# A change to a kernel

A Trainium2 kernel in Tile. Each change is traced through the code before it is run; then its result is given, and at the end why.

## The inputs

From the reference program:

~~~python
kernel_name = 'mk_xattn_ffn_d1_seqx_r2_b9cb98'
~~~

The reference program's inputs, by name, type and shape:

~~~text
x: float32 [16, 512, 512]
ctx_1024: float32 [16, 120, 512]
L0_xattn_Wq: float32 [512, 512]
L0_xattn_Wk: float32 [512, 512]
L0_xattn_Wv: float32 [512, 512]
L0_xattn_Wo: float32 [512, 512]
L0_ffn_w_gate: float32 [1536, 512]
L0_ffn_w_up: float32 [1536, 512]
L0_ffn_w_down: float32 [512, 1536]
~~~

## The kernel

This version passes the check below. Parts that the changes do not touch are left out, as marked.

~~~python
import math
from contextlib import ExitStack
import concourse.bass as bass
import concourse.tile as tile
from concourse import bass_isa, mybir
from concourse.bass import ts
from concourse._compat import with_exitstack
F32 = mybir.dt.float32
F32R = mybir.dt.float32r
I32 = mybir.dt.int32
I16 = mybir.dt.int16
U16 = mybir.dt.uint16
# ... lines 13 to 15 left out
AX = mybir.AxisListType
PSUM = bass.MemoryType.PSUM
DRAM = bass.MemoryType.DRAM
P = 128
# ... lines 20 to 52 left out
):
    nc = tc.nc
    B, S, D = x.shape
    SK = cx.shape[1]
    FF = w_gate.shape[0]
    ND = D // P
    NF = FF // P
    NQ = S // P
    NG = NH // HG
    BC = 4
# ... lines 63 to 65 left out
    const = ctx.enter_context(tc.tile_pool(name="const", bufs=1))
# ... lines 67 to 73 left out
    max_x = const.tile([P, B * NQ], F32, name="max_x")
# ... lines 75 to 93 left out
    class WeightBlock:
# ... lines 95 to 97 left out
        def load(self):
            self.wt = self.pool.tile(
                [P, self.I], F32, tag=f"raw_{self.tag}", name=f"wt_{self.nm}", bufs=1
            )
            nc.sync.dma_start(self.wt, self.w[ts(self.o, P), :])
        def quantize(self):
            pool, I, tag, nm = self.pool, self.I, self.tag, self.nm
            nb = I // WBLOCK
            wb = self.wt.rearrange("p (n k) -> p n k", k=WBLOCK)
            s = pool.tile([P, nb], F32, tag=f"s_{tag}", name=f"ws_{nm}", bufs=1)
            nc.vector.tensor_reduce(s, wb, AX.X, ALU.max, apply_absolute_value=True)
            nc.vector.tensor_scalar(s, s, 1.0 / 7.0, SCALE_MIN, ALU.mult, ALU.max)
            r = pool.tile([P, nb], F32, tag=f"r_{tag}", name=f"wr_{nm}", bufs=1)
            nc.vector.reciprocal(r, s)
            q = pool.tile([P, I], I16, tag=f"q_{tag}", name=f"wq_{nm}", bufs=1)
            qb = q.rearrange("p (n k) -> p n k", k=WBLOCK)
            nc.vector.tensor_tensor(
                qb, wb, r.unsqueeze(2).to_broadcast([P, nb, WBLOCK]), ALU.mult
            )
            nc.vector.tensor_scalar(q, q, 7.0, -8.0, ALU.min, ALU.max)
            nc.vector.tensor_tensor(
                wb, qb, s.unsqueeze(2).to_broadcast([P, nb, WBLOCK]), ALU.mult
            )
        def turn(self, c):
            tp = self.bank(f"tp_{self.nm}_{c}")
            for i in range(4):
                nc.tensor.transpose(tp[:, ts(i, P)], self.wt[:, ts(4 * c + i, P)], ident)
            def rest():
                hf = self.wt[:, ts(c, 512)]
                hi = hf.bitcast(I32)
                lo, mix = (
                    self.pool.tile([P, 512], F32, tag=f"rot_{k}", name=f"w{k}_{self.nm}_{c}", bufs=2)
                    for k in "ta"
                )
                nc.vector.tensor_scalar(hi, tp.bitcast(I32), HI_BITS, None, ALU.bitwise_and)
                nc.vector.tensor_tensor(lo, tp, hf, ALU.subtract)
                nc.scalar.mul(lo, lo, SPLIT)
                nc.gpsimd.tensor_tensor(mix, lo, hf, ALU.subtract)
                for k, t in enumerate((mix, lo, hf)):
                    self.keep(c, k, t)
            return rest
    with ExitStack() as at:
        wpool = at.enter_context(tc.tile_pool(name="at_w", bufs=1))
        p2 = at.enter_context(tc.tile_pool(name="at_2", bufs=2))
        at.enter_context(tc.manual_schedule(engines={ENG.PE, ENG.DVE, ENG.Activation}))
# ... lines 143 to 151 left out
        def transposed(src, rows, dst, nm):
            n = src.shape[1] // P
            tp = bank(f"tp_{nm}").rearrange("p (n r) -> p n r", r=P)
            for i in range(n):
                nc.tensor.transpose(tp[:, i, :rows], src[:, ts(i, P)], ident[:rows, :rows])
            nc.scalar.copy(dst, tp[:, :n, :rows])
# ... lines 158 to 170 left out
        class Keys:
            def __init__(self, c):
                self.c = c
                self.cT = p2.tile([P, ND, SKC], F32, tag="cT", name=f"cT_{c}", bufs=1)
                self.vt = p2.tile([SK, BC, D], F32, tag="vt", name=f"vt_{c}")
                self.kT = p2.tile([P, NG, BC, P], F32, tag="kT", name=f"kT_{c}")
                if c == 0:
                    self.ct = p2.tile([SK, BC, D], F32, tag="vt", name="ct_0")
                    for i in range(BC):
                        nc.sync.dma_start(self.ct[:, i, :], cx[i])
                self.parts = [
                    (f, i) for f in (self.context, self.value, self.key) for i in range(BC)
                ]
            def go_on(self, n):
                for _ in range(n):
                    if self.parts:
                        f, i = self.parts.pop(0)
                        f(i)
            def context(self, i):
                if self.c == 0:
                    ct = self.ct[:, i, :]
                else:
                    ct = p2.tile([SK, D], F32, tag="ct", name=f"ct_{self.c}_{i}")
                    nc.sync.dma_start(ct, cx[self.c * BC + i])
                transposed(ct, SK, self.cT[:, :, ts(i, SK)], f"c_{self.c}_{i}")
            def value(self, i):
                ps = bank(f"vp_{self.c}_{i}")
                for d in range(ND):
                    nc.tensor.matmul(
                        ps[:SK], lhsT=self.cT[:, d, ts(i, SK)], rhs=wv_sb[:, d, :],
# ... lines 201 to 203 left out
            def key(self, g):
                ps = bank(f"kp_{self.c}_{g}")[:, :SKC]
                for d in range(ND):
                    nc.tensor.matmul(
                        ps, lhsT=wk_sb[:, d, ts(g, P)], rhs=self.cT[:, d, :],
                        start=(d == 0), stop=(d == ND - 1),
                    )
                bc = lambda t: t.unsqueeze(1).to_broadcast([P, BC, SK])
                rotate(self.kT[:, g, :, :SK], ps, bc(cos_k), bc(sin_k), f"k_{self.c}_{g}")
                nc.gpsimd.tensor_copy(self.kT[:, g, :, SK:], self.kT[:, g, :, : P - SK])
        class Element:
            def __init__(self, b):
                self.b = b
                self.xt = p2.tile([P, NQ, D], F32, tag="xt", name=f"xt_{b}", bufs=4)
                nc.sync.dma_start(self.xt, x[b].rearrange("(q p) d -> p q d", p=P))
# ... lines 219 to 236 stand in the diff
                for d in range(ND):
                    nc.tensor.matmul(
                        ps, lhsT=wq_sb[:, d, ts(g, P)], rhs=self.xnT[:, d, :],
                        start=(d == 0), stop=(d == ND - 1),
                    )
                def rest():
                    qT = p2.tile([P, S], F32, tag="qT", name=f"qT_{nm}", bufs=5)
                    rotate(qT, ps, cos_q, sin_q, f"q_{nm}")
                    self.qs.append(qT)
                return rest
# ... lines 247 to 250 left out
            def scores(self, g, kT):
                b, qT = self.b, self.qs[g]
                self.st = [
                    ps_st.tile([P, 2, S], F32, tag="st", name=f"st_{b}_{g}_{i}") for i in range(2)
                ]
                for h in range(HG):
                    nc.tensor.matmul(
                        self.st[h // 2][:, h % 2, :], lhsT=kT[ts(h, DK), g, b % BC, :],
                        rhs=qT[ts(h, DK), :], start=True, stop=True, skip_group_check=True,
                    )
                self.mt = mts[(b * NG + g) % 2]
                for i in range(2):
                    nc.vector.tensor_reduce(
                        self.mt[:, 2 * i : 2 * i + 2, :NB],
                        self.st[i].rearrange("p h (c j) -> p h c j", j=DK),
                        AX.X, ALU.max, apply_transpose=True,
                    )
            def maxima(self, g):
                nm = f"{self.b}_{g}"
                tp = bank(f"tm_{nm}")[:, :P]
                nc.tensor.transpose(tp, self.mt.rearrange("p h c -> p (h c)"), ident)
                mx = p2.tile([P, DK], F32, tag="mx", name=f"mx_{nm}")
                nc.vector.tensor_reduce(
                    mx, tp.rearrange("p (a i) -> p i a", i=DK), AX.X, ALU.max
                )
                t = p2.tile([P, NB, DK], F32, tag="nm", name=f"nm_{nm}", bufs=1)
                nc.vector.tensor_tensor(
                    t, mx.unsqueeze(1).to_broadcast([P, NB, DK]),
                    nrow[:, :NB].unsqueeze(2).to_broadcast([P, NB, DK]), ALU.mult,
                )
                self.nm = t.rearrange("p c i -> p (c i)")
            def exponentials(self, g):
                for h in range(HG):
                    nc.tensor.matmul(
                        self.st[h // 2][:, h % 2, :], lhsT=ones[ts(h, DK), :],
                        rhs=self.nm[ts(h, DK), :],
                        start=False, stop=True, skip_group_check=True,
                    )
                self.e[g] = []
                for i in range(2):
                    e = p2.tile([SK, 2, S], F32, tag="e", name=f"e_{self.b}_{g}_{i}", bufs=4)
                    nc.scalar.activation(e, self.st[i][:SK], AF.Exp)
                    self.e[g].append(e)
            def values(self, g, vt):
                b, e = self.b, self.e.pop(g)
                pv = bank(f"pv_{b}_{g}")
                for h in range(HG):
                    nc.tensor.matmul(
                        pv[ts(h, DK), :], lhsT=vt[:, b % BC, ts(g * HG + h, DK)],
                        rhs=e[h // 2][:, h % 2, :], start=True, stop=True,
                    )
                for h in range(HG):
                    nc.tensor.matmul(
                        self.sm[ts(h, DK), :], lhsT=sel[:SK, g, :], rhs=e[h // 2][:, h % 2, :],
# ... lines 305 to 311 left out
            def divide(self, g, part=slice(0, S)):
                n = part.stop - part.start
                ps = bank(f"rp_{self.b}_{g}_{part.start}")[:, :n]
# ... lines 315 to 319 left out
            def output(self, q):
                ps = bank(f"op_{self.b}_{q}")
                for g in range(NG):
                    nc.tensor.matmul(
                        ps, lhsT=self.ao[:, g, ts(q, P)], rhs=wo_sb[:, g, :],
                        start=(g == 0), stop=(g == NG - 1),
                    )
                def rest():
                    b, x1 = self.b, self.xt[:, q, :]
                    nc.vector.tensor_tensor(x1, ps, x1, ALU.add)
                    row_stats(p2, x1, ln_mv[:, b, q, :], f"f_{b}_{q}")
                return rest
            def inverse(self, q=slice(0, NQ)):
                b = self.b
                inverse_std(p2, ln_mv[:, b, q, 1], ln_rstd[:, b, q], f"f_{b}_{q.start}")
# ... lines 335 to 350 stand in the diff
        el = {0: Element(0)}
        wk_sb = load_weight(wk, "wk_sb")
        cos_q = wpool.tile([P, S], F32, name="cos_q")
# ... lines 354 to 357 left out
        el[1] = Element(1)
# ... lines 359 to 364 left out
        nc.vector.tensor_reduce(sign, swap, AX.X, ALU.add, negate=True)
# ... lines 366 to 369 left out
        nc.vector.tensor_reduce(
            row, ident.rearrange("p (h r) -> p r h", r=DK), AX.X, ALU.add
# ... lines 372 to 380 left out
        for h in range(HG):
            nc.vector.memset(rep[ts(h, DK), :, ts(h, DK)], 1.0)
# ... lines 383 to 394 left out
        def gate_weight(o):
            return WeightBlock(
                p2, bank, w_gate, o, lambda c, k, t: nc.sync.dma_start(wg_d[:, o, k, :], t), "wg"
            )
        first = [ahead.tile([P, 2, D], F32, tag="a", name=f"first_{i}") for i in range(2)]
        def first_tokens(q):
            t = first[q // 2][:, q % 2, :]
            nc.sync.dma_start(t, x1_d[0][q])
            nc.gpsimd.tensor_scalar(
                t, t, ln_mv[:, 0, q, 0:1], ln_rstd[:, 0, q : q + 1], ALU.subtract, ALU.mult
            )
            transposed(t, P, t.rearrange("p (d t) -> p d t", t=P), f"first_{q}")
        for q in range(NQ):
            el[0].stats(q)
# ... lines 409 to 462 stand in the diff
                    for i in range(NG):
                        old.divide(i)
# ... lines 465 to 491 stand in the diff
        last.reciprocals(halves[0])
        for g in range(NG):
            last.divide(g, halves[0])
# ... lines 495 to 500 stand in the diff
        for q in range(NQ):
            rest()
            last.inverse(slice(q, q + 1))
# ... lines 504 to 512 stand in the diff
    ff = ctx.enter_context(tc.tile_pool(name="ff", bufs=1))
    ps_tp = ctx.enter_context(tc.tile_pool(name="psf_tp", bufs=2, space=PSUM))
    max_g = small.tile([P, NCH], F32, name="max_g")
# ... lines 516 to 519 left out
    size = dict(apply_absolute_value=True)
    def bank(nm):
        return ps_tp.tile([P, 512], F32, tag="tp", name=nm)
    def over_all(parts, nm):
        n = len(parts)
        m = small.tile([P, n], F32, name=f"part_{nm}")
        for i, t in enumerate(parts):
            nc.vector.tensor_reduce(m[:, i : i + 1], t, AX.X, ALU.max)
        line = bank(f"line_{nm}")
        nc.tensor.transpose(line[:n, :P], m, ident)
        m1 = small.tile([n, 1], F32, name=f"one_{nm}")
        nc.vector.tensor_reduce(m1, line[:n, :P], AX.X, ALU.max)
# ... lines 532 to 545 left out
    class Pieces:
        def __init__(self, pool, tag, shape, bufs, nm):
            self.mix, self.lo, self.hi = (
                pool.tile(shape, F32R, tag=f"{tag}{k}", name=f"{tag}{k}_{nm}", bufs=bufs)
                for k in ("m", "l", "h")
            )
        def all(self):
# ... lines 553 to 564 stand in the diff
        nc.vector.tensor_tensor(
            as_runs(p.lo, q), q, as_runs(p.hi, q).bitcast(F32), ALU.subtract
        )
        nc.vector.scalar_tensor_tensor(
# ... lines 569 to 573 left out
    def sums(ps, j, n, ks, lhs, rhs):
        for k in ks:
# ... lines 576 to 582 left out
    halves = lambda t: t.rearrange("p f (h t) -> p h f t", t=H)
    part = lambda t, b, f: t[b, :, :, 2 * f : 2 * f + 2, :]
    with ExitStack() as gu:
# ... lines 586 to 589 left out
        class Tokens:
            def __init__(self, b, nm):
                self.b, self.nm, self.p = b, f"{nm}_{b}", []
                self.q = xpool.tile([P, NQ, ND, P], I16, tag="xq", name=f"xq_{self.nm}", bufs=2)
            def high(self, engine=nc.vector):
                d = len(self.p)
                self.p.append(Pieces(xpool, "x", [P, S], 8, f"{self.nm}_{d}"))
                split_high(self.p[d], self.q[:, :, d, :], engine)
            def low(self):
                d = len(self.p) - 1
                split_low(self.p[d], self.q[:, :, d, :])
            def split(self):
                self.high()
                self.low()
        class Chunk:
            def __init__(self, w, x, b, f):
                self.w, self.x, self.b, self.f = w, x, b, f
                self.nm = f"{w.nm}_{b}_{f}"
            def begin(self):
                self.ps = ps_mm.tile([P, 2, S], F32, tag="mm", name=f"mm_{self.nm}")
                lhs = lambda j, d: self.w.made[2 * self.f + j][0][:, ts(d, P)]
# ... lines 611 to 615 left out
                        )
            def divide(self):
                nc.scalar.mul(self.ps, self.ps, MIXED)
            def rest(self):
# ... lines 620 to 626 stand in the diff
                self.t = xpool.tile([P, 2, 2, H], F32, tag="t", name=f"t_{self.nm}", bufs=4)
                nc.scalar.copy(self.t, halves(self.ps))
                nc.sync.dma_start(part(dst, self.b, self.f), self.t)
            def largest(self, maxes, **how):
                i = self.b * N2 + self.f
                nc.vector.tensor_reduce(maxes[:, i : i + 1], self.t, AX.XYZ, ALU.max, **how)
        wprep = tc.tile_pool(name="ff_wp", bufs=1)
        wp = wprep.__enter__()
# ... lines 635 to 641 stand in the diff
        for i, t in enumerate(first):
            nc.vector.tensor_scalar(
                xs[0].q[:, 2 * i : 2 * i + 2], t.rearrange("p q (d t) -> p q d t", t=P),
                r_x, None, ALU.mult,
            )
        def load(b):
            xs[b] = Tokens(b, "g")
            xs[b].x1 = wp.tile([P, NQ, D], F32, tag="x1t", name=f"x1t_{b}", bufs=1)
            nc.sync.dma_start(xs[b].x1, x1_d[b].rearrange("q p d -> p q d"))
        def normalize(b):
            for q in range(NQ):
                nc.gpsimd.tensor_scalar(
                    xs[b].x1[:, q, :], xs[b].x1[:, q, :],
                    ln_mv[:, b, q, 0:1], ln_rstd[:, b, q : q + 1], ALU.subtract, ALU.mult,
                )
        def quantize(b):
            xi = wp.tile([P, NQ * D], I16, tag="xi", name=f"xi_{b}")
            nc.scalar.activation(
                xi, xs[b].x1.rearrange("p q d -> p (q d)"), AF.Copy, scale=r_x
            )
            nc.sync.dma_start_transpose(xs[b].q.rearrange("p q d t -> p (q d) t"), xi)
            nc.sync.dma_start(xq_d[b], xs[b].q)
        def up_weight(o):
            keep = lambda c, k, t: nc.sync.dma_start(wu_d[:, o, k, :], t)
            w = WeightBlock(wp, bank, w_up, o, keep, "wu")
            rest = []
            return [
                w.load, w.quantize, lambda: rest.append(w.turn(0)), lambda: rest.pop()()
            ]
        def down_weight(o):
            keep = lambda c, k, t: nc.sync.dma_start(
                wd_d[:, 4 * c : 4 * c + 4, k, ts(o, P)], t.rearrange("p (i q) -> p i q", q=P)
            )
            w = WeightBlock(wp, bank, w_down, o, keep, "wd")
            rest = []
            def turn(c):
                if rest:
                    rest.pop()()
                if c < NF // 4:
                    rest.append(w.turn(c))
            return [w.load, w.quantize, *(lambda c=c: turn(c) for c in range(NF // 4 + 1))]
        for d in range(ND):
            xs[0].high(nc.vector if d < 2 else nc.gpsimd)
# ... lines 685 to 691 stand in the diff
        chunks = [Chunk(wg, b, b, f) for b in range(B) for f in range(N2)]
        chunks += [Chunk(wu, b, b, f) for b in order for f in range(N2)]
        xu = {}
        turns = []
        def tokens_of(i):
            b = chunks[i].b
            return xs[b] if i < NCH or b in order[:2] else xu[b]
        def step(i, before=None, middle=None, after=None):
            nxt = chunks[i + 1] if i + 1 < len(chunks) else None
            if nxt:
                nxt.x = tokens_of(i + 1)
                nxt.begin()
# ... lines 704 to 707 left out
            if nxt:
                nxt.divide()
            if middle:
                middle()
            chunks[i].rest()
            if after:
                after()
        chunks[0].x = xs[0]
# ... lines 716 to 718 left out
        for b in range(B):
            for f in range(N2):
                i = b * N2 + f
                def middle():
                    if f == (0 if b else 2) and b + 1 < B:
                        quantize(b + 1)
                def after():
                    if i > 0:
                        chunks[i - 1].largest(max_g, **size)
# ... lines 728 to 734 stand in the diff
                        normalize(b + 2)
                    if f == 0 and 1 <= b <= NF:
                        ups.extend(up_weight(b - 1))
                    if f == 3 and b % 3 == 2 and b < NF:
                        downs.extend(down_weight(b // 3))
                    for jobs in (downs, ups):
# ... lines 741 to 747 stand in the diff
        by_half = rows.rearrange("p (b h f) -> p b h f", b=B, h=2)
        ap = gu.enter_context(tc.tile_pool(name="ff_act", bufs=2))
        class Gate:
            def __init__(self, g, n, nm):
                self.g, self.n, self.nm = g, n, nm
            def sigmoid(self):
                self.q = ap.tile([P, self.n], I16, tag=f"gq{self.n}", name=f"gq_{self.nm}")
# ... lines 755 to 768 left out
        def gate_load(k):
            if k < NCH:
                c = gate_order[k]
                gt = ap.tile([P, 2, 2, H], F32, tag="gt", name=f"gt_{k}", bufs=6)
                nc.sync.dma_start(gt, part(g_d, c.b, c.f))
                gates[k] = Gate(flat(gt), 2 * S, f"{k}")
                gates[k].tile = gt
# ... lines 776 to 779 left out
        def gate_product(k):
            c, g = gate_order[k], gates[k]
            g.po = ap.tile([P, 2, 2, H], F32, tag="po", name=f"po_{k}")
            nc.gpsimd.tensor_tensor(flat(g.po), flat(g.tile), flat(c.t), ALU.mult)
        def gate_rows(k):
            c = gate_order[k]
            nc.vector.tensor_reduce(
                by_half[:, c.b, :, c.f], gates.pop(k).po, AX.XY, ALU.max, **size
            )
        sig, lag = [], 2
        for k in range(NCH):
            if k in (NCH - 5, NCH - 2):
                lag -= 1
                sig.append([k - lag - 1, k - lag])
            else:
                sig.append([k - lag] if k >= lag else [])
        times = [[]] + sig
        sig.append([])
# ... lines 798 to 806 left out
        R = 2 * H
        NR = NF * S // R
        multiplied, reduced = [], []
        for k in range(NCH):
# ... lines 811 to 814 left out
                    gates[j].sigmoid()
            def middle():
                for j in sig[k]:
# ... lines 818 to 824 stand in the diff
                    b = order[n + 2]
# ... lines 826 to 832 stand in the diff
            for j in times[k]:
                gate_times(j)
            while multiplied:
                gate_rows(multiplied.pop(0))
            step(i, before, middle, None)
            for j in times[k]:
                gate_product(j)
                multiplied.append(j)
            if k == 0:
                chunks[NCH - 1].largest(max_g, **size)
                chunks[NCH - 1].largest(top_g)
            else:
                chunks[i - 1].largest(max_u, **size)
# ... lines 846 to 849 left out
            if k == 3:
# ... lines 851 to 854 left out
                top.times()
                scales_of_p()
                low = small.tile([P, 1], F32, name="low")
# ... lines 858 to 871 stand in the diff
        while len(multiplied) > 1:
            gate_rows(multiplied.pop(0))
        chunks[-1].largest(max_u, **size)
        m_u = over_all([max_u], "u")
        gate_rows(multiplied.pop(0))
        best = small.tile([P, 8], F32, name="best")
        nc.vector.max(best, rows)
        at = small.tile([P, 8], mybir.dt.uint32, name="at")
        nc.vector.max_index(at, best, rows)
        here = small.tile([P, 1], F32, name="here")
        nc.vector.tensor_copy(here, at[:, 0:1])
        elem = small.tile([P, 1], I32, name="elem")
        nc.vector.tensor_scalar(
            elem, here, -(NR - 1) / 2.0, 1.0 / NR, ALU.add, ALU.mult
        )
        nc.vector.scalar_tensor_tensor(
            out=here, in0=elem, scalar=float((P - 1) * NR), in1=here, op0=ALU.mult, op1=ALU.add
        )
        row = small.tile([P, 1], mybir.dt.uint32, name="row")
        nc.vector.tensor_tensor(row, here, first_row, ALU.add)
        got = []
        for k, src in (("p", p_d), ("u", u_d)):
            t = small.tile([P, R], F32, name=f"row_{k}")
            nc.gpsimd.indirect_dma_start(
                out=t, out_offset=None,
                in_=src.rearrange("b p h (k f) t -> (b p h k) (f t)", f=2),
                in_offset=bass.IndirectOffsetOnAxis(ap=row[:, 0:1], axis=0),
            )
            got.append(t)
        s_u, r_u = scale_of(m_u, s_xw, "u")
        nc.vector.tensor_tensor(r_u, r_u, s_xw, ALU.mult)
    with ExitStack() as dn:
        dp = dn.enter_context(tc.tile_pool(name="dn", bufs=2))
# ... lines 905 to 910 left out
        def scales_of_o():
            nc.vector.tensor_tensor(s_pu, s_p, s_u, ALU.mult)
            s, r = scale_of(m_o, s_pu, "o")
            nc.vector.tensor_tensor(r_o, r, s_pu, ALU.mult)
            nc.vector.tensor_scalar(s_ow, s, WHOLE, None, ALU.mult)
        def quantized(t, r, n, k, nm):
            q = dp.tile([P, n], I16, tag=f"{k}q", name=f"{k}q_{nm}", bufs=3)
            nc.scalar.activation(q, t, AF.Copy, scale=r)
            return q
        def largest_product(pq, uq, n, out, nm):
            po = ahead.tile([P, n], F32, tag="a", name=f"po_{nm}")
            nc.vector.tensor_tensor(po, pq, uq, ALU.mult)
            nc.vector.tensor_reduce(out, po, AX.X, ALU.max, **size)
        units = [(b, h) for b in range(B) for h in range(2)]
        def factors(b, h, f):
            out = []
            for k, src in (("p", p_d), ("u", u_d)):
                out.append(dp.tile([P, 4 * H], F32, tag=k, name=f"{k}_{b}_{h}_{f}", bufs=2))
                nc.sync.dma_start(
                    out[-1], src[b, :, h, f : f + 4, :].rearrange("p f t -> p (f t)")
                )
            return out
        class Unit:
            def __init__(self, b, h):
                self.b, self.h, self.nm = b, h, f"d_{b}_{h}"
                self.q, self.o = {}, {}
            def tiles(self):
                self.p = [Pieces(dp, "o", [P, 2, H], 12, f"{self.nm}_{i}") for i in range(NF // 2)]
                self.ps = [
                    ps_d.tile([P, D], F32, tag="dn", name=f"dn_{self.nm}_{j}") for j in range(2)
                ]
            def fetch(self, g):
                self.q[g] = factors(self.b, self.h, 4 * g)
            def cast(self, g):
                p, u = self.q[g]
                nm = f"{self.nm}_{g}"
                self.q[g] = [
                    quantized(t, r, 4 * H, k, nm) for t, r, k in ((p, r_p, "p"), (u, r_u, "u"))
                ]
            def product(self, g):
                oq = dp.tile([P, 4, H], I16, tag="oq", name=f"oq_{self.nm}_{g}", bufs=3)
                pq, uq = self.q.pop(g)
                nc.vector.scalar_tensor_tensor(
                    out=oq.rearrange("p f t -> p (f t)"), in0=pq, scalar=r_o, in1=uq,
                    op0=ALU.mult, op1=ALU.mult,
                )
                self.o[g] = oq
            def high(self, g, engine):
                for j in range(2):
                    split_high(
                        self.p[2 * g + j], self.o[g][:, 2 * j : 2 * j + 2, :], engine
                    )
            def low(self, g):
                for j in range(2):
                    split_low(self.p[2 * g + j], self.o[g][:, 2 * j : 2 * j + 2, :])
            def matmuls(self, j, k, f):
                nc.tensor.matmul(
                    self.ps[j], lhsT=self.p[f // 2].all()[k][:, f % 2, ts(j, P)],
                    rhs=wd.made[f][k], start=(k == 0 and f == 0),
                    stop=(k != 1 and f == NF - 1), skip_group_check=True,
                )
            def sums(self, j, ks):
                for k in ks:
                    for f in range(NF):
# ... lines 975 to 977 left out
            def load(self):
                self.x1 = ahead.tile([P, 2, D], F32, tag="a", name=f"x1_{self.nm}")
                nc.sync.dma_start(
                    self.x1,
                    x1_d[self.b][2 * self.h : 2 * self.h + 2].rearrange("q p d -> p q d"),
                )
            def finish(self):
# ... lines 985 to 989 left out
                nc.sync.dma_start(
                    out[self.b, ts(self.h, H), :].rearrange("(q p) d -> p q d", p=P), self.x1,
                )
        us = [Unit(b, h) for b, h in units]
        def first_pieces():
            u = us[0]
# ... lines 996 to 1002 stand in the diff
            if n == 0:
                for f in range(NF):
                    for j in range(2):
                        u.matmuls(j, 0, f)
# ... lines 1007 to 1013 stand in the diff
                nxt.high(0, nc.gpsimd)
            u.divide(0)
            if n > 0:
                u.sums(1, (0,))
            if nxt:
                nxt.cast(1)
                nxt.product(1)
                nxt.high(1, nc.gpsimd)
            u.divide(1)
            u.sums(0, (1, 2))
            if n > 0:
                us[n - 1].finish()
            if nxt:
                nxt.cast(2)
                nxt.low(0)
                nxt.product(2)
                nxt.high(2, nc.gpsimd)
            u.sums(1, (1, 2))
            if nxt:
                nxt.low(1)
                nxt.low(2)
        def first_unit():
            scales_of_o()
            first_pieces()
            unit(0)
# ... lines 1039 to 1044 stand in the diff
                u.tiles()
            pq, uq = (quantized(t, r, R, k, "best") for t, r, k in zip(got, (r_p, r_u), "pu"))
            m2 = small.tile([P, 2], F32, name="m2")
            largest_product(pq, uq, R, m2[:, 0:1], "best")
            nc.vector.tensor_scalar(m2[:, 1:2], best[:, 1:2], r_u, r_p, ALU.mult, ALU.mult)
            nc.vector.tensor_scalar(m2[:, 1:2], m2[:, 1:2], OVER, OVER_ALL, ALU.mult, ALU.add)
# ... lines 1051 to 1061 stand in the diff
            for i, unit_f in enumerate(every):
                p, _ = factors(*unit_f)
                nc.vector.tensor_reduce(max_p[:, i : i + 1], p, AX.X, ALU.max, **size)
            nc.vector.tensor_copy(m_p, over_all([max_p], "all_p"))
            scales_of_p()
            max_o = small.tile([P, len(every)], F32, name="max_o")
            for i, unit_f in enumerate(every):
                nm = f"all_{i}"
                q = [
                    quantized(t, r, 4 * H, k, nm)
                    for t, r, k in zip(factors(*unit_f), (r_p, r_u), "pu")
                ]
                largest_product(*q, 4 * H, max_o[:, i : i + 1], nm)
            nc.vector.tensor_copy(m_o, over_all([max_o], "all_o"))
            for g in range(3):
                us[0].fetch(g)
                us[0].cast(g)
            first_unit()
        with tc.manual_schedule(engines=engines):
            us[0].load()
            for n in range(1, len(us)):
                if n + 1 < len(us):
                    us[n + 1].tiles()
                us[n].load()
                unit(n)
            us[-1].finish()
# ... lines 1088 to 1104 left out
def kernel(**inputs):
# ... lines 1106 to 1114 left out
    for name, a in given.items():
        a = _np.ascontiguousarray(a)
        arrays[f"in_{name}_dram"] = a
        args.append(nc.dram_tensor(f"in_{name}_dram", a.shape, _mybir.dt.from_np(a.dtype), kind="ExternalInput").ap())
    for i, (shape, dtype) in enumerate(_OUTS):
        dt = _mybir.dt.from_np(_np.dtype(dtype))
        args.append(nc.dram_tensor(f"out_{i}_dram", shape, dt, kind="ExternalOutput").ap())
# ... lines 1122 to 1126 left out
~~~

## The check

Each version is built for the chip and then run in the instruction-level simulator with its race detector on. The run must end, and the outputs must be finite and agree with the reference within bounds. A version can fail by a data race, a semaphore race, a deadlock, NaN or inf, wrong values, a read of memory that it has not written, or a refusal by the build. The simulator fills memory that was never written with NaN and refuses most reads of bytes that still belong to an earlier tile. Tile gives a tile its slot at its first write; tiles of one tag take their slots in the order in which the code first writes them, while other ready work may be reordered; a deadlock over slots is found when the kernel is built. The race detector takes semaphore waits and drains, with what follows from them, as order. Queue order serves between TensorE's matmuls and transposes, except in the row-tile case below; on another engine it does not order a compute instruction's write after an earlier compute instruction's read, whatever the distance. It also counts as data races, when nothing orders them, two engines on one PSUM bank and 32-partition quadrant, reads included; two matmuls from different row tiles of one tiling mode into one bank and quadrant; and two Pool instructions in which different Q7 cores both read or both write the same 16 partitions, the cores being counted from each operand's start partition. A wait on an engine's compute instruction covers its earlier compute instructions. Most reads of SBUF or PSUM bytes last written under another tensor's name are refused, padding included.

## Change 1, to the kernel above

~~~diff
--- before.py
+++ after.py
@@ -219,18 +219,20 @@
                 self.mv = p2.tile([P, NQ, 2], F32, tag="mv", name=f"mv_{b}")
                 self.rstd = p2.tile([P, NQ], F32, tag="rstd", name=f"rstd_{b}")
                 self.xnT = p2.tile([P, ND, S], F32, tag="xnT", name=f"xnT_{b}")
-                self.qs = []
+                self.qs, self.xn = [], {}
             def stats(self, q):
                 row_stats(p2, self.xt[:, q, :], self.mv[:, q, :], f"a_{self.b}_{q}")
                 if q == NQ - 1:
                     inverse_std(p2, self.mv[:, :, 1], self.rstd, f"a_{self.b}")
-            def turn(self, q, engine=nc.gpsimd):
+            def normalize(self, q, engine=nc.gpsimd):
                 xn = p2.tile([P, D], F32, tag="xn", name=f"xn_{self.b}_{q}", bufs=3)
                 engine.tensor_scalar(
                     xn, self.xt[:, q, :], self.mv[:, q, 0:1], self.rstd[:, q : q + 1],
                     ALU.subtract, ALU.mult,
                 )
-                transposed(xn, P, self.xnT[:, :, ts(q, P)], f"x_{self.b}_{q}")
+                self.xn[q] = xn
+            def turn(self, q):
+                transposed(self.xn.pop(q), P, self.xnT[:, :, ts(q, P)], f"x_{self.b}_{q}")
             def query(self, g):
                 nm = f"{self.b}_{g}"
                 ps = bank(f"qp_{nm}")
@@ -335,16 +337,19 @@
             def end(self):
                 b = self.b
                 nc.sync.dma_start(x1_d[b].rearrange("q p d -> p q d"), self.xt)
-            def largest(self, q, engine=nc.gpsimd):
+            def end_normalize(self, q, engine=nc.gpsimd):
                 b = self.b
                 xn = p2.tile([P, D], F32, tag="xn", name=f"xn1_{b}_{q}", bufs=3)
                 engine.tensor_scalar(
                     xn, self.xt[:, q, :], ln_mv[:, b, q, 0:1], ln_rstd[:, b, q : q + 1],
                     ALU.subtract, ALU.mult,
                 )
-                i = b * NQ + q
+                self.xn[q] = xn
+            def largest(self, q):
+                i = self.b * NQ + q
                 nc.vector.tensor_reduce(
-                    max_x[:, i : i + 1], xn, AX.X, ALU.max, apply_absolute_value=True
+                    max_x[:, i : i + 1], self.xn.pop(q), AX.X, ALU.max,
+                    apply_absolute_value=True,
                 )
         keys = {0: Keys(0)}
         wv_sb = load_weight(wv, "wv_sb")
@@ -409,54 +414,66 @@
         keys[0].go_on(2 * BC)
         tables()
         for q in range(NQ):
-            el[0].turn(q, nc.vector)
+            el[0].normalize(q, nc.vector)
+            el[0].turn(q)
         for q in range(NQ):
             el[1].stats(q)
         keys[0].go_on(BC)
         for g in range(NG):
             rest = el[0].query(g)
-            el[1].turn(g, nc.vector)
+            el[1].normalize(g, nc.vector)
+            el[1].turn(g)
             rest()
         for b in range(B):
             here, nxt, old, older = (el.get(b + i) for i in (0, 1, -1, -2))
             if b + 2 < B:
                 el[b + 2] = Element(b + 2)
             new = el.get(b + 2)
+            weight = gate_weight(b - 1) if 1 <= b <= NF else None
             if b % BC == 1 and b // BC + 1 < B // BC:
                 keys[b // BC + 1] = Keys(b // BC + 1)
             kvs = keys.get(b // BC + 1)
             for g in range(NG):
-                if here and g == 0:
+                if g == 0:
                     here.attend()
-                if here:
-                    here.scores(g, keys[b // BC].kT)
+                here.scores(g, keys[b // BC].kT)
                 rest = []
                 if g < 3:
                     if nxt:
                         rest.append(nxt.query((0, 2, 3)[g]))
                 elif old:
                     rest.append(old.output(2))
-                if here:
-                    here.maxima(g)
+                here.maxima(g)
                 for f in rest:
                     f()
-                if g > 0 and here:
+                if g > 0:
                     here.values(g - 1, keys[b // BC].vt)
-                if g == 0 and old:
+                elif old:
                     old.values(NG - 1, keys[(b - 1) // BC].vt)
-                if here:
-                    here.exponentials(g)
-                if g == 0 and 1 <= b <= NF:
-                    w = gate_weight(b - 1)
-                    w.load()
+                here.exponentials(g)
+                if weight and g == 1:
+                    weight.load()
+                if weight and g == 3:
+                    weight.quantize()
+                if older and g in (1, 2):
+                    for q in (2 * g - 2, 2 * g - 1):
+                        older.largest(q)
+                if older and g < 2:
+                    for q in (2 * g, 2 * g + 1):
+                        older.end_normalize(q)
+                if new and g in (1, 2):
+                    for q in (2 * g - 2, 2 * g - 1):
+                        new.stats(q)
+                if new and g == 2:
+                    for q in range(3):
+                        new.normalize(q)
+                if b == B - 1:
+                    first_tokens(g)
                 if g == 0:
                     if old:
                         old.reciprocals()
                     if nxt:
                         nxt.query(1)()
-                if g == (0 if b < B - 1 else 3) and older:
-                    for q in range(NQ):
-                        older.largest(q)
                 if g < 2 and kvs:
                     kvs.go_on(2)
                 if g == 1 and old:
@@ -465,27 +482,24 @@
                 if g == 2 and old:
                     for q in range(2):
                         old.output(q)()
-                if g == 2 and 1 <= b <= NF:
-                    w.quantize()
-                if g in (1, 2) and new:
-                    for i in range(2):
-                        new.stats(2 * (g - 1) + i)
-                if b == B - 1:
-                    first_tokens(g)
                 if g == 3:
+                    if new:
+                        new.turn(0)
+                        new.normalize(3)
                     if old:
                         old.output(3)()
                         old.end()
                         old.inverse()
-                    if 1 <= b <= NF:
-                        rest_w = w.turn(0)
                     if new:
-                        new.turn(0)
-                    if 1 <= b <= NF:
-                        rest_w()
+                        new.turn(1)
+                    if weight:
+                        rest = weight.turn(0)
                     if new:
-                        for q in range(1, NQ):
-                            new.turn(q)
+                        new.turn(2)
+                    if weight:
+                        rest()
+                    if new:
+                        new.turn(3)
         old, last = el[B - 2], el[B - 1]
         halves = [slice(i * S // 2, (i + 1) * S // 2) for i in range(2)]
         last.values(NG - 1, keys[(B - 1) // BC].vt)
@@ -495,6 +509,7 @@
         last.reciprocals(halves[1])
         rest = last.output(0)
         for q in range(NQ):
+            old.end_normalize(q)
             old.largest(q)
         for g in range(NG):
             last.divide(g, halves[1])
@@ -504,9 +519,11 @@
             if q < NQ - 1:
                 rest = last.output(q + 1)
             if q > 0:
-                last.largest(q - 1, nc.vector)
+                last.end_normalize(q - 1, nc.vector)
+                last.largest(q - 1)
         last.end()
-        last.largest(NQ - 1, nc.vector)
+        last.end_normalize(NQ - 1, nc.vector)
+        last.largest(NQ - 1)
     H = S // 2
     N2 = NF // 2
     small = ctx.enter_context(tc.tile_pool(name="small", bufs=1))
@@ -553,12 +570,14 @@
             return (self.mix, self.lo, self.hi)
     class Weights:
         def __init__(self, w_d, nm):
-            self.w_d, self.nm, self.made = w_d, nm, []
-        def load(self, n=1):
-            for f in range(len(self.made), min(len(self.made) + n, NF)):
-                t = ff.tile([P, 3, 512], F32R, tag="w", name=f"{self.nm}_{f}", bufs=13)
-                nc.sync.dma_start(t.bitcast(F32), self.w_d[:, f, :, :])
-                self.made.append([t[:, k, :] for k in range(3)])
+            self.w_d, self.nm, self.made = w_d, nm, {}
+        def load(self, fs, ks=(0, 1, 2)):
+            for f in fs:
+                p = self.made.setdefault(f, {})
+                for k in ks:
+                    t = ff.tile([P, 512], F32R, tag=f"w{k}", name=f"{self.nm}_{f}_{k}", bufs=13)
+                    nc.sync.dma_start(t.bitcast(F32), self.w_d[:, f, k, :])
+                    p[k] = t
     def split_high(p, q, engine=nc.vector):
         engine.tensor_scalar(as_runs(p.hi, q), q, TO_256, TO_256, ALU.add, ALU.subtract)
     def split_low(p, q):
@@ -620,7 +639,7 @@
                 for j in range(2):
                     sums(
                         self.ps, j, ND, (1, 2),
-                        lambda j, d: [p[:, ts(d, P)] for p in self.w.made[2 * self.f + j]],
+                        lambda j, d: {k: p[:, ts(d, P)] for k, p in self.w.made[2 * self.f + j].items()},
                         lambda j, d: self.x.p[d].all(),
                     )
             def out(self, dst):
@@ -635,7 +654,9 @@
         wg = Weights(wg_d, "wg")
         wu = Weights(wu_d, "wu")
         wd = Weights(wd_d, "wd")
-        wg.load(4)
+        wg.load((0, 1), (0,))
+        wg.load((0, 1), (1, 2))
+        wg.load((2, 3))
         s_x, r_x = scale_of(over_all([max_x], "x"), 1.0, "x")
         s_xw = small.tile([P, 1], F32, name="s_xw")
         xs = {0: Tokens(0, "g")}
@@ -685,7 +706,7 @@
             xs[0].low()
         load(1)
         normalize(1)
-        wg.load(NF - 4)
+        wg.load(range(4, NF))
         nc.sync.dma_start(xq_d[0], xs[0].q)
         nc.vector.tensor_scalar(s_xw, s_x, WHOLE, None, ALU.mult)
         order = [B - 1, B - 2, *range(B - 2)]
@@ -728,7 +749,8 @@
                         chunks[i - 1].largest(top_g)
                     for _ in range((f in (3, 4)) * 2 if b == 0 else f in range(1, 5)):
                         if b + 1 < B:
-                            xs[b + 1].split()
+                            xs[b + 1].high(nc.gpsimd if b else nc.vector)
+                            xs[b + 1].low()
                     if f == 2 and b + 2 < B:
                         load(b + 2)
                     if f == 4 and b + 2 < B:
@@ -741,7 +763,7 @@
                         if jobs:
                             jobs.pop(0)()
                     if b == B - 1:
-                        wu.load(1 if f == 0 else 2)
+                        wu.load((0,) if f == 0 else (2 * f - 1, 2 * f))
                 if b == B - 1 and f == 0:
                     wprep.__exit__(None, None, None)
                 step(i, None, middle, after)
@@ -818,7 +840,7 @@
                     gates[j].sigmoid2()
             def after():
                 if k == 0:
-                    wu.load(1)
+                    wu.load((NF - 1,))
                 if splits:
                     xu[order[n + 1]].low()
                 if n + 2 < B and f == ND:
@@ -826,7 +848,7 @@
                     xu[b] = Tokens(b, "u")
                     nc.sync.dma_start(xu[b].q, xq_d[b])
                 if n == B - 1:
-                    wd.load(1 if f == 0 else 2)
+                    wd.load((0,) if f == 0 else (2 * f - 1, 2 * f), (0,))
             splits = 1 <= n < B - 1 and f < ND
             if splits:
                 xu[order[n + 1]].high(nc.gpsimd)
@@ -858,14 +880,15 @@
                 nc.vector.tensor_scalar(low, m_p, P_LEAST * U16_ONE, None, ALU.is_lt)
                 nc.gpsimd.iota(first_i, pattern=[[0, 1]], base=0, channel_multiplier=NF)
                 nc.vector.tensor_copy(first_row, first_i)
-            after()
             if k == 0:
                 gate_load(0)
-            gate_load(k + 1)
+                gate_load(1)
+            gate_load(k + 2)
+            after()
         for j in times[NCH]:
             gate_times(j)
         chunks[-1].out(u_d)
-        wd.load(NF)
+        wd.load((NF - 1,), (0,))
         for j in times[NCH]:
             gate_product(j)
             multiplied.append(j)
@@ -996,7 +1019,9 @@
             for g in range(3):
                 u.product(g)
                 u.high(g, nc.gpsimd if g else nc.vector)
-                u.low(g)
+                if g:
+                    u.low(g - 1)
+            u.low(2)
         def unit(n):
             u = us[n]
             nxt = us[n + 1] if n + 1 < len(us) else None
@@ -1007,7 +1032,7 @@
             else:
                 u.sums(0, (0,))
             if nxt:
-                for g in range(3):
+                for g in range(n == 1, 3):
                     nxt.fetch(g)
                 nxt.cast(0)
                 nxt.product(0)
@@ -1039,6 +1064,7 @@
         with tc.manual_schedule(engines=engines):
             for g in range(3):
                 us[0].fetch(g)
+            wd.load(range(NF), (1, 2))
             for g in range(2):
                 us[0].cast(g)
             for u in us[:2]:
@@ -1051,11 +1077,12 @@
             m2a = over_all([m2[:, 0:1], m2[:, 1:2]], "o")
             us[0].cast(2)
             nc.vector.tensor_copy(m_o, m2a[:, 0:1])
-            first_unit()
             unsure = small.tile([P, 1], F32, name="unsure")
             nc.vector.tensor_tensor(unsure, m2a[:, 1:2], m2a[:, 0:1], ALU.is_ge)
             again = small.tile([P, 1], I32, name="again")
             nc.vector.tensor_tensor(again, unsure, low, ALU.max)
+            first_unit()
+            us[2].fetch(0)
         with tc.If(nc.values_load(again[0:1, 0:1], min_val=0, max_val=1)):
             every = [(b, h, f) for b, h in units for f in range(0, NF, 4)]
             max_p = small.tile([P, len(every)], F32, name="max_p")
~~~

### Trace

1. The hunks in order.
- `Element.turn` splits into `normalize` (writes tag `xn`, bufs=3) and `turn` (PE transpose); `self.xn` holds the tiles.
- `largest` splits into `end_normalize` (tag `xn`) and `largest` (DVE reduce into `max_x`).
- The prologue calls the pair in sequence.
- Main loop: `weight.load` to g=1, `quantize` to g=3; `older.end_normalize` at g=0,1; `older.largest` at g=1,2; `new.normalize(0..2)` at g=2; `new.turn` spread through g=3 (tags `xn`, `raw_wg`, PSUM `bank`).
- Two tail hunks: `end_normalize` then `largest`.
- `Weights.load`: one `[P,3,512]` tile of tag `w` becomes three `[P,512]` tiles of tags `w0..w2`, bufs=13 each.
- `rest` passes a dict of pieces; the `wg` and `wu` loads take index lists.
- `xs[b+1].high` moves to GpSimd for b>0.
- `wd` piece 0 loads in the up loop, pieces 1 and 2 in the down phase.
- `gate_load(k + 2)`, with `after()` last (tag `gt`, bufs=6).
- `first_pieces`: `low` lags by one.
- `unit(1)` skips `fetch(0)`; `us[2].fetch(0)` moves before `tc.If` (tags `p`, `u`, bufs=2).
- `unsure`/`again` move before `first_unit()`.

2. Sizes. `(0, 2, 3)[g]` plus `query(1)` gives NG=4 and `output(0..3)` gives NQ=4. `wu` gets 0, then (2f−1, 2f) for f=1..N2−1, then NF−1. The old code made 1 + 2(N2−1) + 1 = NF loads, so the lists agree. Three groups of four in `fetch` give NF=12 and N2=6.

3. Can the three `xn` slots deadlock? In a middle b:
- g=0 writes older 0 and 1, so 2 are live.
- g=1 runs `largest(0,1)`, then writes older 2 and 3, again 2 live.
- g=2 runs `largest(2,3)` on DVE, then `new.normalize(0,1,2)`, 3 live.
- g=3 runs `new.turn(0)`, then `normalize(3)` takes that slot; turns 1 to 3 free the rest.

Every releasing read precedes, in code order, the write that needs the slot. `normalize` at g=2 follows `stats(3)` of the same trip, which writes `rstd`. `end_normalize` reads `ln_rstd` of b−2, written by `old.inverse()` at g=3 of the previous b. `el.get(-1)` and `el.get(-2)` are None for b=0. At b=B−1, older is fully reduced by g=2. The count never exceeds 3.

4. Gate weight. `load` at g=1, `quantize` at g=3, `turn(0)` later in g=3, `rest()` after `new.turn(2)`. `tp` stays held while `new.turn(2)` takes another bank. The old order also held `tp` across one `new.turn(0)`, so two live banks were already needed, and `rest` releases it next. Rebinding `rest` at g=3 comes after `for f in rest` has run, so nothing is lost.

5. Weight slots. Each tag sees wg 0..11, wu 0..11, wd 0..11 in order with 13 slots. The bytes per partition stay 3 × 13 × 2048 = 79,872.
- wu 0 takes the spare slot, and wu 1 and 2 at f=1 wait on wg 0 and 1, released by chunk (B−1, 0), already issued.
- `wd` piece 0 follows the same counts against `wu`: 0, then 1..10, then 11 after the loop. All twelve are loaded.
- Pieces 1 and 2 of all twelve load after the last `wu` reader and before `u.sums(0, (1, 2))` inside `first_unit`.
- `unit(0)` first uses `wd.made[f][0]` only.
- `begin` uses `made[...][0]`, a valid dict key.

The body of `sums` is left out; the dict has keys 0..2, which serve an index by `k`. The weights are complete before each use.

6. `xs[b+1].high(nc.gpsimd)`: all operands are in SBUF and both start at partition 0, so each Q7 core handles its own 16 partitions. Its GpSimd neighbours are `normalize(b+2)` and the `mix` subtraction, both also from partition 0. `low` on DVE reads `p.hi` through a tracked tile dependency. No cross-core overlap arises.

7. `gt` slots. At the end of trip k, gates up to k+2 are loaded. `sig[k]` holds k−2 early on, `times[k]` = `sig[k−1]` holds k−3, and `gate_product(k−3)` is issued in trip k before the load. That leaves k−2..k+2 live, 5 of 6. Lines 776 to 779 (`gate_times`) are left out. `gate_load` guards `k < NCH`, so the last two trips load nothing. The pool suffices.

8. `first_pieces`: product 0, high 0, product 1, high 1, low 0, product 2, high 2, low 1, low 2. `oq` has bufs=3 and two are live at most. Each `low` follows its `high`.

9. `unsure` and `again` read `m2a` and `low`, both written earlier; `first_unit` does not feed them.

10. Which tiles does the hoisted fetch hold? `factors` allocates `dp.tile(..., tag=k, ..., bufs=2)`, one `p` and one `u` per call. The order of first writes per tag before the `If` is:
- us0 g0, g1, g2, each released by `us[0].cast(g)`;
- inside `unit(0)`, where `range(n == 1, 3)` is `range(0, 3)`, us1 g0, g1, g2, released by `nxt.cast(0..2)`;
- us2 g0, from `us[2].fetch(0)`.

The only reader of us2 g0 is `nxt.cast(0)` in `unit(1)`, which lies after the `If` block. So one of two slots of each tag is occupied for the whole block. The DMA itself waits only for the slot of us1 g1, which is released.

11. Can the block run on one slot per tag?
- First loop: `p, _ = factors(*unit_f)`. Each `p` is released by its reduce, and each `u` has no reader, so it is released after its DMA. Trip 0 takes the free slot, and trip i waits on trip i−1.
- Second loop: one `factors` call per trip, then `quantized` reads `p` and `u` once each. One slot per tag is enough.
- `us[0].fetch(g)` is followed at once by `us[0].cast(g)`, for g = 0, 1, 2.
- `first_unit()` in the block runs `unit(0)`: `nxt.fetch(0..2)` are issued on the sync queue, then the casts on ScalarE. With one slot, fetch 1 waits on `cast(0)`, and fetch 2 waits on `cast(1)`.

Does `cast(0)` or `cast(1)` depend on a sync instruction queued behind fetch 2? `cast(0)` needs fetch 0 and `r_p`, `r_u`. `cast(1)` follows `u.divide(0)` on ScalarE, which needs matmuls on weights already resident. `unit(0)` has no `finish` (`n > 0`), so it issues no further sync DMA. The `pq`/`uq` slots (bufs=3) are freed by `product`. The chain serializes without a cycle.

12. Is the prefetched data valid on both paths? It is raw `p_d`/`u_d`, complete before the down phase and not rewritten in the block. The scales `r_p` and `r_u` are applied at `cast(0)` after the block. `us[2].q[0]` is not touched by the block, since `unit(0)` uses only `us[0]` and `us[1]`. In `unit(1)`, fetch 1 takes the free slot and fetch 2 waits on `cast(0)`. For n ≥ 2, `range(0, 3)` fetches all three. Each group of `us[2]` and later is fetched exactly once.

13. Weighing. No certain fault was found in the printed lines. The riskiest new access is the us2 g0 pair held across `tc.If`, which halves the `p` and `u` slots inside the block. It is closed by `us[0].fetch(g)` followed by `us[0].cast(g)`, and by `nxt.cast(0)` depending only on its own fetch. A slot deadlock found at build is the residual risk there, followed by the tight `xn` count of exactly 3. The forecast is a pass.

Verdict before the run: it passes the check (chance of passing: 77 in 100).

### Result

The version deadlocked.

~~~text
DeadlockException: Deadlock detected!
Tile p_0_0_0_15069 (needed by I-15067, BassTileConditionalBlock from kernel.py::1086) is waiting for a slot of tag 'p' of pool 'dn' (bufs=2); only 1 of that tag's slots is held (by p_1_0_0_15048), but this control-flow block can't start until as many are free as its body uses.
If the tiles on a line above must be live at the same time, raise bufs= for their tag or give some of them another tag.
  line 1149, in kernel: with _tile.TileContext(nc) as tc:
~~~

## Trying a fix

The message names `p_0_0_0_15069`, a tile of the `tc.If` body, as waiting, and `p_1_0_0_15048` as the holder. `units` runs (0,0), (0,1), (1,0), so the holder is `us[2]`, group 0, fetched by the added `us[2].fetch(0)` before the block. Its only reader is `nxt.cast(0)` in `unit(1)`, after the block. The body calls `factors` repeatedly on tag `p`, which has `bufs=2`, and the block starts only with as many slots free as its body uses. One is free; the block waits for a release that lies behind it. Tag `u` is held likewise. While the block's body uses both tags as it does here, the repair must leave both free at the block's entry. Fetching first thing after the block does so, keeps the fetch ahead of `unit(1)`, and adds no buffers, which the body might claim too.

~~~diff
--- before.py
+++ after.py
@@ -1083,5 +1083,4 @@
             nc.vector.tensor_tensor(again, unsure, low, ALU.max)
             first_unit()
-            us[2].fetch(0)
         with tc.If(nc.values_load(again[0:1, 0:1], min_val=0, max_val=1)):
             every = [(b, h, f) for b, h in units for f in range(0, NF, 4)]
@@ -1106,4 +1105,5 @@
             first_unit()
         with tc.manual_schedule(engines=engines):
+            us[2].fetch(0)
             us[0].load()
             for n in range(1, len(us)):
~~~

At the block all six `p` and `u` pairs of `us[0]` and `us[1]` have been cast, so both slots per tag are free. After it, `us[2]` group 0 takes one slot and group 1 the other; group 2 follows `cast(0)`. `range(n == 1, 3)` still gives each group of `us[2]` and later one fetch. No space is added. The remaining risk is a later fault, such as a race, that the stopped build hid; the moved line itself brings little. Chance of passing: 88 in 100.

The patched version passed the check.

The pass confirms that the held slot was the fault and that the later build and run hid no second one; the patched version was not run on a chip. The patch cures the fault for the check. It gives up one part of the change: the fetch of `us[2]` group 0 ahead of `tc.If`. Separate tags for that pair might keep the fetch there, if the memory has room.

## Why change 1 failed

The rule comes from the message: a control-flow block cannot start until as many slots of a tag are free as its body uses. A tile of such a tag that is held at entry, that the block's body does not use, and whose reader cannot run before the block therefore blocks it for good when the slots left free are fewer than the body uses. The kernel before the change was protected because `unit(1)` fetched all three groups after the block, so no `p` or `u` tile lived across it.

On a chip. The build stops while the instructions are being ordered, so no program exists and nothing reaches a chip.

The trace in hindsight. Step 10 found the right tile: "one of two slots of each tag is occupied for the whole block". Step 11 then asked "Can the block run on one slot per tag?" and closed with "The chain serializes without a cycle". It assumed, without checking, that tiles inside `tc.If` take slots one at a time, as in straight-line code.

The printed code gave reason to test that assumption: the body calls `factors` on the same tags, and its `unit(0)` issues three fetches before `nxt.cast(0)`. Step 13 named this access the riskiest but was wrong to call it closed.

The second risk named there, three live `xn` tiles, was no fault: the patched version leaves those lines as they were and passes. The same holds for the weight loads of step 5 and the `gt` slots of step 7.

To carry over. When a load is hoisted above a `tc.If` and its reader lies after the block, check whether the block's body allocates tiles of the same tag. The held slot is missing at entry, and the block does not start until as many slots are free as its body uses.
